# A change to a kernel

A Trainium2 kernel in raw Bass. Each change is traced through the code before it is run; then its result is given, and at the end why.

## The inputs

From the reference program:

~~~python
kernel_name = 'mk_xattn_seq_d4_seqx_r8_3c2079'
~~~

The reference program's inputs, by name, type and shape:

~~~text
x: float32 [8, 128, 256]
ctx_2048: float32 [8, 128, 256]
mask_Bx1xSxS2_ff0: float32 [8, 1, 128, 128]
mask_1x1xSxS2_fc1: float32 [1, 1, 128, 128]
mask_Bx1xSxS2_ff1: float32 [8, 1, 128, 128]
L0_xattn_Wqkv0: float32 [3072, 128]
L0_xattn_Wqkv1: float32 [3072, 128]
L0_xattn_Winj0: float32 [3072, 128]
L0_xattn_Winj1: float32 [3072, 128]
L0_xattn_Wo: float32 [128, 1024]
L0_xattn_bo: float32 [128]
L0_xattn_r_w_bias: float32 [16, 64]
L1_xattn_Wq: float32 [256, 256]
L1_xattn_bq: float32 [256]
L1_xattn_Wk: float32 [256, 64]
L1_xattn_bk: float32 [64]
L1_xattn_Wv: float32 [256, 64]
L1_xattn_bv: float32 [64]
L1_xattn_Wo: float32 [256, 256]
L1_xattn_bo: float32 [256]
L1_xattn_gamma: float32 [256]
L1_xattn_beta: float32 [256]
L2_xattn_ln1_scale: float32 [256]
L2_xattn_ln1_offset: float32 [256]
L2_xattn_wq1: float32 [256, 2048]
L2_xattn_bq1: float32 [2048]
L2_xattn_wk1: float32 [256, 2048]
L2_xattn_bk1: float32 [2048]
L2_xattn_wv1: float32 [256, 2048]
L2_xattn_bv1: float32 [2048]
L2_xattn_wo1: float32 [2048, 256]
L2_xattn_bo1: float32 [256]
L2_xattn_bias_k1: float32 [1, 1, 16, 128]
L2_xattn_bias_v1: float32 [1, 1, 16, 128]
L2_xattn_ln2_scale: float32 [256]
L2_xattn_ln2_offset: float32 [256]
L2_xattn_wq2: float32 [256, 2048]
L2_xattn_bq2: float32 [2048]
L2_xattn_wk2: float32 [256, 2048]
L2_xattn_bk2: float32 [2048]
L2_xattn_wv2: float32 [256, 2048]
L2_xattn_bv2: float32 [2048]
L2_xattn_wo2: float32 [2048, 256]
L2_xattn_bo2: float32 [256]
L2_xattn_bias_k2: float32 [1, 1, 16, 128]
L2_xattn_bias_v2: float32 [1, 1, 16, 128]
L2_xattn_ln_mlp_scale: float32 [256]
L2_xattn_ln_mlp_offset: float32 [256]
L2_xattn_w_fc1: float32 [256, 1024]
L2_xattn_b_fc1: float32 [1024]
L2_xattn_w_fc2: float32 [1024, 256]
L2_xattn_b_fc2: float32 [256]
L3_xattn_ln1_s: float32 [256]
L3_xattn_ln1_b: float32 [256]
L3_xattn_w_qkv: float32 [256, 768]
L3_xattn_b_qkv: float32 [768]
L3_xattn_w_ao: float32 [256, 256]
L3_xattn_b_ao: float32 [256]
L3_xattn_ln2_s: float32 [256]
L3_xattn_ln2_b: float32 [256]
L3_xattn_w_q: float32 [256, 256]
L3_xattn_b_q: float32 [256]
L3_xattn_w_kv: float32 [256, 512]
L3_xattn_b_kv: float32 [512]
L3_xattn_w_co: float32 [256, 256]
L3_xattn_b_co: float32 [256]
L3_xattn_ln3_s: float32 [256]
L3_xattn_ln3_b: float32 [256]
L3_xattn_w1: float32 [256, 1024]
L3_xattn_b1: float32 [1024]
L3_xattn_w2: float32 [1024, 256]
L3_xattn_b2: float32 [256]
~~~

## The kernel

This version passes the check below. Parts that the changes do not touch are left out, as marked.

~~~python
from contextlib import ExitStack
import numpy as np
import concourse.bass as bass
from concourse import mybir
F32 = mybir.dt.float32
F32R = mybir.dt.float32r
ALU = mybir.AluOpType
ACT = mybir.ActivationFunctionType
AX = mybir.AxisListType
P = 128
B = 8
D = 256
# ... lines 13 to 28 left out
class Shared:
    def __init__(self, nc, ctx, ins):
# ... lines 31 to 61 left out
        self.PT = sb("probsT", [P, 2, 1024])
# ... lines 63 to 95 left out
    def counts(self, kind, **totals):
        out = []
        for name, total in totals.items():
            if (kind, name) not in self.shared:
                self.shared[kind, name] = [self.sem(f"{kind}_{name}"), 0]
            entry = self.shared[kind, name]
            out.append(Count(*entry))
            entry[1] += total
        return out
# ... lines 105 to 108 left out
        self.sem, self.base = sem, base
def wait(e, count, value):
    if isinstance(count, Count):
        e.wait_ge(count.sem, count.base + value)
    else:
        e.wait_ge(count, value)
PAIRS = [(0, 0), (0, 1), (1, 0)]
PARTS = [(c, *pair) for c in range(KC) for pair in PAIRS]
class Layer0:
# ... lines 118 to 125 left out
    def __init__(self, g):
# ... lines 127 to 135 left out
        self.s_full = s("l0_s_banks_full")
# ... lines 137 to 147 left out
        self.t_full = s("l0_t_bank_full")
        self.pt0 = s("l0_probsT_half0_ready")
        self.pt1 = s("l0_probsT_half1_ready")
        self.c_full = s("l0_c_bank_full")
        self.ctx = s("l0_ctx_ready")
        self.acc_done = s("l0_acc_units_done")
        self.nmax = s("l0_negmax_ready")
# ... lines 155 to 181 left out
        self.PT = g.PT[:, :, :].rearrange("p n (j h l) -> p n j h l", j=2, h=2)
# ... lines 183 to 232 left out
    def pe(self, e):
# ... lines 234 to 267 left out
        def scores(n):
# ... lines 269 to 280 left out
            mm.then_inc(self.s_full, 1)
        def transposes(n, jt):
            if jt == 0:
# ... lines 284 to 287 left out
                else:
                    e.wait_ge(self.pt1, n)
# ... lines 290 to 295 left out
            mm.then_inc(self.t_full, 1)
        def context(n):
# ... lines 298 to 300 left out
            e.wait_ge(self.pt1, n + 1)
            if n >= 1:
                e.wait_ge(self.ctx, n)
            for j in range(2):
                for h in range(2):
                    mm = e.matmul(g.pC[64 * h:64 * h + 64, 0:D], self.v[:, slot, j, 64 * h:64 * h + 64],
                                  self.PT[:, n % 2, j, h, :], start=j == 0, stop=j == 1)
            mm.then_inc(self.c_full, 1)
# ... lines 309 to 372 left out
    def act(self, e):
# ... lines 374 to 395 left out
        def exps(n, h):
            e.wait_ge(self.nmax, 2 * n + h + 1)
            if n >= 4:
                e.wait_ge(self.t_full, 2 * (n - 4) + 2)
# ... lines 400 to 404 left out
        def evacuate_t(n):
            e.wait_ge(self.t_full, 2 * n + 2)
            e.activation(self.PT[:, n % 2, 1, :, :], g.pT[:, :].rearrange("p (h l) -> p h l", h=2),
                         ACT.Copy).then_inc(self.pt1, 1)
# ... lines 409 to 414 left out
        for n in range(self.N + 4):
# ... lines 416 to 420 left out
            if 0 <= n - 2 < self.N:
                evacuate_t(n - 2)
# ... lines 423 to 441 left out
    def dve(self, e):
        g = self.g
        def maxes(n, h):
            e.wait_ge(self.s_full, n + 1)
            e.tensor_reduce(self.st[:, 1, n % 4, h, :], self.S[h], AX.X, ALU.max, negate=True)\
                .then_inc(self.nmax, 1)
# ... lines 448 to 450 left out
        def evacuate_t(n):
            e.wait_ge(self.t_full, 2 * n + 1)
            e.tensor_copy(self.PT[:, n % 2, 0, :, :], g.pT[:, :].rearrange("p (h l) -> p h l", h=2))\
                .then_inc(self.pt0, 1)
        def evacuate_c(n):
            e.wait_ge(self.c_full, n + 1)
# ... lines 457 to 496 left out
        for n in range(self.N + 4):
# ... lines 498 to 500 left out
            if 0 <= n - 2 < self.N:
                evacuate_t(n - 2)
# ... lines 503 to 617 left out
class Norm:
    def __init__(self, g, x_ready, cols, split=False):
        self.g, self.x_ready, self.cols, self.split = g, x_ready, cols, split
        self.dst = g.hT
        if split:
            (self.hi, self.lo) = g.counts("norm_split", high_ready=B, low_ready=B)
        (self.stats, self.aggr, self.veps, self.rstd, self.h, self.t_full, self.done) = g.counts(
# ... lines 625 to 635 left out
    def normalise(self, e, c):
        wait(e, self.rstd, c + 1)
        if c >= 2:
            wait(e, self.t_full, c - 1)
# ... lines 640 to 642 left out
    def transposes(self, e, c, bank):
# ... lines 644 to 648 left out
        mm.then_inc(self.t_full.sem, 1)
    def evacuate(self, e, c, bank):
        wait(e, self.t_full, c + 1)
# ... lines 652 to 664 left out
    def low(self, e, c):
        for b in (2 * c, 2 * c + 1):
            wait(e, self.hi, b + 1)
            hi, lo = (self.g.split[:, 1, part, :, b * P:b * P + P] for part in range(2))
# ... lines 669 to 691 left out
        for sem, value in self.prev:
# ... lines 693 to 709 left out
        for sem, value in self.free:
# ... lines 711 to 725 left out
class Project:
    def __init__(self, g, name, prev, w_loaded, q_src, kv_src, wq, wk, wv, bq, bk, bv, groups,
# ... lines 728 to 731 left out
        (self.full, self.qk, self.vs, self.ones) = g.counts(
# ... lines 733 to 741 left out
    def sp(self, e):
        pass
    def project(self, e, which):
        n = 4 * which
        for half in range(2):
            if half == 1 and not (self.keys_ahead and which == 0):
                for sem, value in self.prev:
                    wait(e, sem, value)
            for m in range(2):
                if n >= 4:
                    wait(e, self.qk, n - 3)
                for c in range(KC):
                    mm = e.matmul(self.banks[n % 4][:, :], self.ws[which][:, c, m * P:m * P + P],
                                  self.srcs[which][:, c, half * HALF:half * HALF + HALF],
                                  start=c == 0, stop=c == KC - 1)
                mm.then_inc(self.full.sem, 1)
                n += 1
    def pe(self, e):
        for sem, value in self.half_prev + self.w_loaded:
            wait(e, sem, value)
        if not self.keys_ahead:
            self.project(e, 0)
        self.project(e, 1)
        width = self.wv.shape[2]
        for b in range(B):
            if b < 4:
                wait(e, self.qk, 5 + b)
            else:
                wait(e, self.vs, b - 3)
            for c in range(KC):
                mm = e.matmul(self.banks[b % 4][:, 0:width], self.kv_src[:, c, b * P:b * P + P],
                              self.wv[:, c, :], start=c == 0, stop=c == KC - 1)
            mm.then_inc(self.full.sem, 1)
    def evacuate(self, e, which):
        n, dst = 4 * which, (self.kT, self.qT)[which]
        for half in range(2):
            for m in range(2):
                wait(e, self.full, n + 1)
                ts = slice(half * HALF, half * HALF + HALF)
                if which == 0 and self.hd == 16:
                    for j in range(2):
                        i = e.activation(dst[:, m, j, ts], self.banks[n % 4][:, :], ACT.Identity,
                                         scale=self.g.head16[:, j:j + 1],
                                         bias=self.bs[0][:, 2 * m + j:2 * m + j + 1])
                else:
                    i = e.activation(dst[:, m, ts], self.banks[n % 4][:, :], ACT.Identity,
                                     bias=self.bs[which][:, m:m + 1])
                i.then_inc(self.qk.sem, 1)
                n += 1
    def act(self, e):
        if not self.keys_ahead:
            self.evacuate(e, 0)
        self.evacuate(e, 1)
    def dve(self, e):
        n = self.hd * self.groups
        wait(e, self.ones, 2)
        for b in range(B):
            wait(e, self.full, 8 + b + 1)
            e.tensor_tensor(self.vx[:, b, :, 0:self.hd],
                            self.banks[b % 4][:, 0:n].rearrange("p (g n) -> p g n", g=self.groups),
                            self.bv[:, 0:n].rearrange("p (g n) -> p g n", g=self.groups),
                            ALU.add).then_inc(self.vs.sem, 1)
    def pool(self, e):
        for sem, value in self.prev:
            wait(e, sem, value)
        flat = self.vx.rearrange("p b g n -> p (b g) n")
        e.memset(flat[:, :, self.hd:self.hd + 1], 1.0).then_inc(self.ones.sem, 1)
        wait(e, self.ones, 1)
        e.memset(flat[:, :, self.hd + 1:32], 0.0).then_inc(self.ones.sem, 1)
    def drained(self):
        return [(self.qk, 8), (self.vs, B), (self.ones, 2)]
class SmallHeads:
    def __init__(self, g, name, project, hd, scale, multiply, masks_ready, wo, bo, x_read, one_mask=False):
        self.g, self.hd, self.scale, self.multiply = g, hd, scale, multiply
        self.n1 = self.cross = None
        self.wo, self.bo, self.x_read, self.one_mask = wo, bo, x_read, one_mask
        self.q_ready = [(project.qk, 8), (project.vs, B), (project.ones, 2)]
        self.keys_ready = [(project.qk, 4)]
        self.masks_ready = masks_ready
        self.per_batch = 2 if hd == 8 else 1
# ... lines 822 to 836 stand in the diff
        self.km = g.km[:, :, :].rearrange("p n (j t) -> p n j t", j=4)
        self.sm = [g.sm[:, :, :].rearrange("p n t -> p (n t)")]
        self.sm += [g.E[:, 2 * i:2 * i + 2, :].rearrange("p n t -> p (n t)") for i in range(2)]
        self.PT = [g.PT[:, :, :].rearrange("p n t -> p (n t)"), g.hT[:, :, :].rearrange("p c t -> p (c t)")]
        self.oT = [g.cx_all[:, 512 * i:512 * (i + 1)] for i in range(2)]
        spare = g.bv[:, :, :] if multiply else g.amask[:, 0:4, :].rearrange("p b t -> p (b t)")
        self.cxT = spare if multiply else spare.rearrange("p (n t) -> p n t", n=2)
        self.nm = [g.st[:, 16 * i:16 * (i + 1)] for i in range(3)]
        self.rc = [g.st[:, 144 + 16 * i:160 + 16 * i] for i in range(2)]
        self.bS, self.bT, self.bC, self.bX = g.s4, g.t2, g.c1, g.x1
        self.last_use = None
    def sp(self, e):
        pass
    def unit(self, r):
        return divmod(r, self.per_batch)
    def last_of_batch(self, r):
        return 0 <= r < self.R and (r + 1) % self.per_batch == 0
    def heads(self, slot):
        return slot.rearrange("p (n t) -> p n t", t=P)
    def pool(self, e):
        g = self.g
        for sem, value in self.keys_ready:
            wait(e, sem, value)
        def mask_keys(r):
            b, m = self.unit(r)
            if r >= 3:
                wait(e, self.s_full, r - 2)
            e.tensor_tensor(self.km[:, r % 3], self.kT[:, m, b * P:b * P + P].unsqueeze(1)
                            .broadcast_to([P, 4, P]),
                            g.head8.unsqueeze(2).broadcast_to([P, 4, P]), ALU.mult)\
                .then_inc(self.keys.sem, 1)
        def add_masks(r, part):
            b = 0 if self.one_mask else self.unit(r)[0]
# ... lines 870 to 876 stand in the diff
            e.tensor_tensor(s, s, self.nm[r % 3][:, 4 * c:4 * c + 4].unsqueeze(2).broadcast_to([P, 4, P]),
                            ALU.add).then_inc(self.shifted.sem, 1)
        if not self.multiply:
            mask_keys(0)
            mask_keys(1)
        wait(e, *self.x_read)
        for b in range(B):
            e.tensor_tensor(g.x[:, b, :], g.x[:, b, :], self.bo, ALU.add).then_inc(self.xb.sem, 1)
        for sem, value in self.masks_ready:
            wait(e, sem, value)
        if self.cross:
# ... lines 888 to 901 stand in the diff
            for c in range(4):
                shift(r, c)
        if self.cross:
            for c in range(2):
                self.n1.rstd_of(e, c)
            for c in range(2):
                self.cross.norms[0].rstd_of(e, c)
    def pe(self, e):
        g = self.g
        for sem, value in self.q_ready:
            wait(e, sem, value)
        def scores(r):
            b, m = self.unit(r)
            bs = slice(b * P, b * P + P)
            if r >= 1:
                wait(e, self.scaled, self.parts * r)
            if self.multiply:
                for m in range(2):
                    for c in range(4):
                        rows = slice(32 * c, 32 * c + 32)
                        mm = e.matmul(self.bS[:, c, m * D:m * D + D], self.qT[rows, m, bs],
                                      self.kT[rows, m, :, bs], start=True, stop=True)
            else:
                wait(e, self.keys, r + 1)
                for c in range(4):
                    rows = slice(32 * c, 32 * c + 32)
                    mm = e.matmul(self.bS[:, c, :], self.qT[rows, m, bs], self.km[rows, r % 3],
                                  start=True, stop=True)
            mm.then_inc(self.s_full.sem, 1)
        def transposes(r, half):
            wait(e, self.exp, 2 * r + half + 1)
            if half == 1:
                wait(e, self.pt0, r + 1)
            elif r >= 1:
                wait(e, self.pt1, r)
            for k in range(8):
                at = (8 * half + k) * P
                mm = e.transpose(self.bT[:, k // 4, (k % 4) * P:(k % 4) * P + P],
                                 self.sm[r % 3][:, at:at + P], g.ident)
            mm.then_inc(self.t_full.sem, 1)
        def context(r):
            b, m = self.unit(r)
            wait(e, self.pt0, r + 1)
            wait(e, self.pt1, r + 1)
            if r >= 1:
                wait(e, self.ot, r)
            PT = self.PT[r % 2]
            if self.multiply:
                for c in range(4):
                    for s in range(4):
                        head, at = 8 * (s // 2) + 2 * c + s % 2, (4 * c + s) * P
                        mm = e.matmul(self.bC[32 * s:32 * s + 32, c * P:c * P + P],
                                      self.vx[:, b, head, :], PT[:, at:at + P], start=True, stop=True)
            else:
                for c in range(4):
                    mm = e.matmul(self.bC[32 * c:32 * c + 32, :], self.vx[:, b, 4 * m + c, :],
                                  PT[:, 512 * c:512 * c + 512], start=True, stop=True)
            mm.then_inc(self.c_full.sem, 1)
        def claim(after):
            if self.last_use:
                wait(e, *self.last_use)
            self.last_use = after
        def back_transposes(r):
            wait(e, self.ot, r + 1)
            claim((self.ctx, r + 1))
            for k in range(4):
                mm = e.transpose(self.bX[:, k * P:k * P + P], self.oT[r % 2][:, k * P:k * P + P], g.ident)
            mm.then_inc(self.tb_full.sem, 1)
        def normalised_transposes(b):
            wait(e, self.ctx, self.per_batch * (b + 1))
            claim((self.cx, b + 1))
            for c in range(KC):
                mm = e.transpose(self.bX[:, c * P:c * P + P], g.v[:, b, c * P:c * P + P], g.ident)
            mm.then_inc(self.ct_full.sem, 1)
        def output(b):
            claim((self.x, b + 1))
            for c in range(KC):
                mm = e.matmul(self.bX[:, 0:D], self.cxT[:, b % 2, c * P:c * P + P], self.wo[:, c, :],
                              start=c == 0, stop=c == KC - 1)
            mm.then_inc(self.o_full.sem, 1)
        for t in range(self.R + 6):
            if 0 <= t - 4 < self.R:
                back_transposes(t - 4)
            if t < self.R:
                scores(t)
            if 0 <= t - 2 < self.R:
                transposes(t - 2, 0)
            if self.last_of_batch(t - 5):
                normalised_transposes(self.unit(t - 5)[0])
            if 0 <= t - 3 < self.R:
                context(t - 3)
            if self.last_of_batch(t - 5):
                output(self.unit(t - 5)[0])
            if 0 <= t - 2 < self.R:
                transposes(t - 2, 1)
            if self.cross and t >= self.R + 2:
                self.cross.pe_key(e, t - self.R - 2)
    def act(self, e):
        g = self.g
        def exps(r, half):
            s = self.sm[r % 3]
            whole = slice(1024 * half, 1024 * half + 1024)
            wait(e, self.shifted, 4 * r + 2 * half + 2)
            e.activation(s[:, whole], s[:, whole], ACT.Exp).then_inc(self.exp.sem, 1)
        def evacuate_t(r, half):
            wait(e, self.t_full, 2 * r + half + 1)
            if r >= 2:
                wait(e, self.c_full, r - 1)
            e.activation(self.PT[r % 2][:, 1024 * half:1024 * half + 1024],
                         self.bT[:, :, :].rearrange("p n t -> p (n t)"), ACT.Copy)\
                .then_inc((self.pt0, self.pt1)[half].sem, 1)
        def evacuate_c(r):
            wait(e, self.c_full, r + 1)
            if r >= 2:
                wait(e, self.tb_full, r - 1)
            e.activation(self.oT[r % 2], self.bC[:, :], ACT.Copy).then_inc(self.ot.sem, 1)
        def evacuate_ct(b):
            wait(e, self.ct_full, b + 1)
            if b >= 2:
                wait(e, self.o_full, b - 1)
            e.activation(self.cxT[:, b % 2, :], self.bX[:, 0:D], ACT.Copy).then_inc(self.cx.sem, 1)
        if self.cross:
            self.cross.act_first(e)
        for t in range(self.R + 6):
            if self.multiply:
                if 0 <= t - 4 < self.R:
                    evacuate_c(t - 4)
                if 0 <= t - 2 < self.R:
                    exps(t - 2, 0)
                    exps(t - 2, 1)
                if self.last_of_batch(t - 5):
# ... lines 1033 to 1038 stand in the diff
                if self.last_of_batch(t - 5):
                    evacuate_ct(self.unit(t - 5)[0])
                if 0 <= t - 2 < self.R:
                    evacuate_t(t - 2, 0)
                if 0 <= t - 3 < self.R:
                    evacuate_c(t - 3)
                if 0 <= t - 1 < self.R:
                    exps(t - 1, 0)
                if 0 <= t - 2 < self.R:
                    evacuate_t(t - 2, 1)
            if self.cross and t >= self.R + 2:
                self.cross.act_key(e, t - self.R - 2)
    def dve(self, e):
        g, hd = self.g, self.hd
        for sem, value in self.masks_ready:
            wait(e, sem, value)
        def scale_and_mask(r, part=0):
            b = 0 if self.one_mask else self.unit(r)[0]
            n = 4 // self.parts
            if part == 0:
                wait(e, self.s_full, r + 1)
                if r >= 3:
                    wait(e, self.t_full, 2 * (r - 3) + 2)
            e.scalar_tensor_tensor(out=self.heads(self.sm[r % 3])[:, 4 * n * part:4 * n * (part + 1), :],
                                   in0=self.heads(self.bS[:, n * part:n * (part + 1), :]
                                                  .rearrange("p c t -> p (c t)")),
                                   scalar=self.scale,
                                   in1=g.mask[:, b, :].unsqueeze(1).broadcast_to([P, 4 * n, P]),
                                   op0=ALU.mult, op1=ALU.mult if self.multiply else ALU.add)\
                .then_inc(self.scaled.sem, 1)
# ... lines 1069 to 1086 stand in the diff
            bank = self.bX[:, :].rearrange("p (n k) -> p n k", k=32)
            e.reciprocal(self.rc[r % 2], bank[:, :, hd]).then_inc(self.rec.sem, 1)
            wait(e, self.rec, r + 1)
            e.tensor_tensor(g.v[:, b, 16 * hd * m:16 * hd * (m + 1)].rearrange("p (n d) -> p n d", d=hd),
                            bank[:, :, 0:hd], self.rc[r % 2].unsqueeze(2).broadcast_to([P, 16, hd]),
                            ALU.mult).then_inc(self.ctx.sem, 1)
        def add_x(b):
            wait(e, self.xb, b + 1)
            wait(e, self.o_full, b + 1)
# ... lines 1096 to 1113 stand in the diff
                if 0 <= t - 4 < self.R:
                    normalise(t - 4)
                if t < self.R:
                    scale_and_mask(t)
                if self.last_of_batch(t - 5):
                    add_x(self.unit(t - 5)[0])
                if t < self.R:
                    maxes(t)
            if self.cross:
                first = self.cross.norms[0]
                for c in range(2):
                    if t == self.R:
                        self.n1.statistics(e, c)
                    if t == self.R + 1 + c:
                        self.n1.finish(e, c)
                        first.statistics(e, c)
                    if t == self.R + 3 + c:
                        first.normalise(e, c)
    def drained(self):
        return [(self.x, B)]
class NormRows:
    def __init__(self, g, name, x_ready, eps, gamma, beta):
        self.g, self.x_ready, self.eps, self.gamma, self.beta = g, x_ready, eps, gamma, beta
        (self.stats, self.aggr, self.veps, self.rstd, self.scaled, self.x) = g.counts(
            "norm_rows", stats_ready=B, mean_var_ready=B, var_eps_ready=GROUPS, rstd_ready=GROUPS,
            scaled_ready=B, x_ready=B)
        self.bn = g.st[:, 64:112].rearrange("p (b k) -> p b k", b=B)
        self.mv = g.st[:, 112:128].rearrange("p (b k) -> p b k", b=B)
        self.ve = g.st[:, 128:136]
        self.rs = g.st[:, 136:144]
    def statistics(self, e, c):
        g = self.g
        row_stats(self, e, c)
        for b in (2 * c, 2 * c + 1):
            wait(e, self.aggr, b + 1)
            e.scalar_tensor_tensor(out=g.x[:, b, :], in0=g.x[:, b, :], scalar=self.mv[:, b, 0:1],
                                   in1=self.gamma, op0=ALU.subtract, op1=ALU.mult)\
                .then_inc(self.scaled.sem, 1)
    def rstd_of(self, e, c):
        row_rstd(self, e, c)
    def finish(self, e, c):
        g = self.g
        wait(e, self.rstd, c + 1)
        for b in (2 * c, 2 * c + 1):
            wait(e, self.scaled, b + 1)
            e.scalar_tensor_tensor(out=g.x[:, b, :], in0=g.x[:, b, :], scalar=self.rs[:, b:b + 1],
                                   in1=self.beta, op0=ALU.mult, op1=ALU.add).then_inc(self.x.sem, 1)
class Mlp:
    def __init__(self, g, name, norm, func, b1, b2, ins_names, w_free, between=False):
        self.g, self.norm, self.func, self.b1, self.b2 = g, norm, func, b1, b2
        self.ins_names, self.w_free, self.between = ins_names, w_free, between
        (self.w_loaded, self.xb, self.f_full, self.gelu, self.o_full, self.x) = g.counts(
            "mlp", weights_loaded=32, x_plus_bias_ready=B, hidden_in_bank=16,
            gelu_ready=16, output_in_bank=B, x_ready=B)
        self.gT = [g.big[:, 4096 * i:4096 * (i + 1)].rearrange("p (f t) -> p f t", f=8) for i in range(2)]
        self.bF = [g.acc[0], g.acc[1], g.pS[0], g.pS[1]]
        self.bO = [g.pT, g.pC]
    def sp(self, e):
        pass
    def load(self, e):
        g = self.g
        for sem, value in self.w_free:
            wait(e, sem, value)
        e.dma_start(g.w1[:, :, :], g.ins[self.ins_names[0]]).then_inc(self.w_loaded.sem, 16)
        e.dma_start(g.w2[:, :, :], g.ins[self.ins_names[1]]).then_inc(self.w_loaded.sem, 16)
    def pool(self, e):
        wait(e, self.norm.h, B)
        for b in range(B):
            e.tensor_tensor(self.g.x[:, b, :], self.g.x[:, b, :], self.b2, ALU.add)\
                .then_inc(self.xb.sem, 1)
    def pe(self, e):
        g = self.g
        wait(e, self.w_loaded, 32)
        for half in range(2):
            wait(e, self.norm.done, 4 * (half + 1))
            for f in range(8):
                n = 8 * half + f
                if n >= 4:
                    wait(e, self.gelu, n - 3)
                for c in range(KC):
# ... lines 1194 to 1229 left out
class CrossLayers:
# ... lines 1231 to 1242 left out
    def __init__(self, g, a1, n1, split, bo, norms, w_free):
# ... lines 1244 to 1256 left out
        self.s_full, self.s_free = s("l2_s_bank_full"), s("l2_s_bank_free_by_act")
        self.nmax, self.rec = s("l2_negmax_ready"), s("l2_recip_ready")
        self.norm = s("l2_probs_normalised")
        self.v_full, self.v_ready = s("l2_values_in_bank"), s("l2_values_ready")
        self.t_full, self.pt = s("l2_t_bank_full"), s("l2_probsT_ready")
        self.c_full, self.c_hi, self.ctx = s("l2_c_bank_full"), s("l2_ctx_high_ready"), s("l2_ctx_ready")
# ... lines 1263 to 1286 left out
        self.PT = g.PT[:, :, 0:D].rearrange("p n (h t) -> p n h t", h=2)
# ... lines 1288 to 1328 left out
        for sem, value in self.w_free:
# ... lines 1330 to 1355 left out
        which, h = divmod(j, 2)
# ... lines 1357 to 1374 left out
    def pe_key(self, e, n):
        if n == 0:
            for sem, value in self.split.drained():
                wait(e, sem, value)
            wait(e, self.a1.pt1, self.a1.R)
        self.project(e, self.first_keys[n])
    def pe(self, e):
        g = self.g
        issued = {"t": 0, "v": 0}
        def project_v(n):
# ... lines 1385 to 1390 left out
            if n < 2:
                wait(e, self.a1.scaled, self.a1.R)
# ... lines 1393 to 1399 left out
        def scores(n):
# ... lines 1401 to 1411 left out
            mm.then_inc(self.s_full, 1)
        def transposes(n):
# ... lines 1414 to 1419 left out
            mm.then_inc(self.t_full, 1)
            issued["t"] = n + 1
        def context(n):
# ... lines 1423 to 1428 left out
            for h in range(2):
                mm = e.matmul(g.pC[:, h * P:h * P + P], g.v[:, n % B, h * P:h * P + P],
                              self.PT[:, n % 2, h, :], start=True, stop=True)
            mm.then_inc(self.c_full, 1)
# ... lines 1433 to 1477 left out
        which, h = divmod(j, 2)
# ... lines 1479 to 1516 left out
    def act(self, e):
        g = self.g
        def exps(n):
            e.wait_ge(self.nmax, n + 1)
            if n >= 4:
                e.wait_ge(self.t_full, n - 3)
# ... lines 1523 to 1527 left out
        def evacuate_t(n):
            e.wait_ge(self.t_full, n + 1)
            e.activation(self.PT[:, n % 2], g.pT[:, 0:D].rearrange("p (h t) -> p h t", h=2),
                         ACT.Copy).then_inc(self.pt, 1)
# ... lines 1532 to 1538 left out
        for t in range(self.N):
            if t >= 1:
                evacuate_t(t - 1)
# ... lines 1542 to 1561 left out
        evacuate_t(self.N - 1)
    def dve(self, e):
# ... lines 1564 to 1570 left out
        def maxes(n):
            e.wait_ge(self.s_full, n + 1)
            e.tensor_reduce(self.st[:, 1, n % 4, :], self.bS[:, 0:2 * (P + 1)]
                            .rearrange("p (h t) -> p h t", h=2), AX.X, ALU.max, negate=True)\
                .then_inc(self.nmax, 1)
# ... lines 1576 to 1582 left out
        def evacuate_c(n):
# ... lines 1584 to 1586 left out
            e.wait_ge(self.c_full, n + 1)
# ... lines 1588 to 1654 left out
    def learnt_keys(self, e, i):
        if i >= 2:
            e.wait_ge(self.s_full, self.last_unit(i - 2) + 1)
# ... lines 1658 to 1666 left out
    def pool(self, e):
# ... lines 1668 to 1672 left out
        wait(e, self.a1.t_full, 2 * self.a1.R)
# ... lines 1674 to 1756 left out
        self.sem = g.sem(f"{name}_loaded")
    def sp(self, e):
        for sem, value in self.free:
# ... lines 1760 to 1770 left out
        self.sem = g.sem(f"{name}_amask_ready")
    def pool(self, e):
        for sem, value in self.loaded + self.free:
# ... lines 1774 to 1850 left out
        for sem, value in self.prev:
# ... lines 1852 to 1935 left out
~~~

## The check

Each version is built for the chip and then run in the instruction-level simulator with its race detector on. The run must end, and the outputs must be finite and agree with the reference within bounds. A version can fail by a data race, a semaphore race, a deadlock, NaN or inf, wrong values, a read of memory that it has not written, or a refusal by the build. The simulator fills memory that was never written with NaN and refuses most reads of bytes that still belong to an earlier tile.

## Change 1, to the kernel above

~~~diff
--- before.py
+++ after.py
@@ -822,15 +822,16 @@
         self.R = R = B * self.per_batch
         self.parts = 2 if multiply else 1
         H = self.parts
-        (self.keys, self.s_full, self.scaled, self.masked, self.masked_hi, self.nmax, self.shifted, self.exp,
+        (self.keys, self.s_full, self.scaled, self.nmax, self.shifted, self.exp,
          self.t_full, self.pt0, self.pt1, self.c_full, self.ot, self.tb_full, self.rec, self.ctx,
          self.xb, self.ct_full, self.cx, self.o_full, self.x) = g.counts(
             "small_heads", keys_masked=0 if multiply else R, scores_in_bank=R, scores_scaled=H * R,
-            low_heads_masked=16 * R if multiply else 0, high_heads_masked=16 * R if multiply else 0, negmax_ready=H * R,
+            negmax_ready=H * R,
             scores_shifted=4 * R, exp_ready=2 * R, transposed_in_bank=2 * R,
             probsT_half0_ready=R, probsT_half1_ready=R, contextT_in_bank=R, contextT_ready=R,
             context_in_bank=R, recip_ready=R, context_ready=R, x_plus_bias_ready=B,
             normalised_in_bank=B, normalisedT_ready=B, output_in_bank=B, x_ready=B)
+        self.masked = [g.counts("small_heads", **{f"masks_added_{i}": 8 * R if multiply else 0})[0] for i in range(4)]
         self.qT = project.qT
         self.kT = project.kT
         self.vx = project.vx
@@ -870,7 +871,7 @@
             wait(e, self.scaled, 2 * r + part + 1)
             e.dma_start(self.heads(self.sm[r % 3])[:, 8 * part:8 * part + 8, :],
                         g.amask[:, b, :].unsqueeze(1).broadcast_to([P, 8, P]), accum_op=ALU.add)\
-                .then_inc((self.masked, self.masked_hi)[part].sem, 16)
+                .then_inc(self.masked[2 * (r % 2) + part].sem, 16)
         def shift(r, c):
             wait(e, self.nmax, 2 * r + c // 2 + 1 if self.multiply else r + 1)
             s = self.heads(self.sm[r % 3])[:, 4 * c:4 * c + 4, :]
@@ -888,14 +889,11 @@
             self.cross.pool_first(e)
         for r in range(self.R):
             if self.multiply:
-                for part in range(2):
-                    add_masks(r, part)
-                    for c in range(2 * part, 2 * part + 2):
-                        if r >= 1:
-                            shift(r - 1, c)
-                if r == self.R - 1:
-                    for c in range(4):
-                        shift(r, c)
+                add_masks(r, 0)
+                add_masks(r, 1)
+                for k in range(r - 1, r + r // (self.R - 1)):
+                    for c in range(4 if k >= 0 else 0):
+                        shift(k, c)
                 continue
             if r + 2 < self.R:
                 mask_keys(r + 2)
@@ -1033,6 +1031,7 @@
                     evacuate_ct(self.unit(t - 5)[0])
                 if 0 <= t - 2 < self.R:
                     evacuate_t(t - 2, 0)
+                    evacuate_t(t - 2, 1)
             else:
                 if 0 <= t - 2 < self.R:
                     exps(t - 2, 1)
@@ -1069,18 +1068,12 @@
         def maxes(r, part=0):
             n = 16 // self.parts
             if self.multiply:
-                wait(e, (self.masked, self.masked_hi)[part], 16 * (r + 1))
+                wait(e, self.masked[2 * (r % 2) + part], 16 * (r // 2 + 1))
             else:
                 wait(e, self.scaled, r + 1)
             e.tensor_reduce(self.nm[r % 3][:, n * part:n * (part + 1)],
                             self.heads(self.sm[r % 3])[:, n * part:n * (part + 1), :], AX.X, ALU.max,
                             negate=True).then_inc(self.nmax.sem, 1)
-        def evacuate_t(r):
-            wait(e, self.t_full, 2 * r + 2)
-            if r >= 2:
-                wait(e, self.c_full, r - 1)
-            e.tensor_copy(self.PT[r % 2][:, 1024:2048], self.bT[:, :, :].rearrange("p n t -> p (n t)"))\
-                .then_inc(self.pt1.sem, 1)
         def normalise(r):
             b, m = self.unit(r)
             wait(e, self.tb_full, r + 1)
@@ -1096,18 +1089,14 @@
             e.tensor_tensor(g.x[:, b, :], self.bX[:, 0:D], g.x[:, b, :], ALU.add).then_inc(self.x.sem, 1)
         for t in range(self.R + 6):
             if self.multiply:
-                if 0 <= t - 3 < self.R:
-                    evacuate_t(t - 3)
+                if t < self.R:
+                    scale_and_mask(t, 0)
+                    scale_and_mask(t, 1)
                 if 0 <= t - 4 < self.R:
                     normalise(t - 4)
                 if 0 <= t - 1 < self.R:
                     maxes(t - 1, 0)
-                if t < self.R:
-                    scale_and_mask(t, 0)
-                if 0 <= t - 1 < self.R:
                     maxes(t - 1, 1)
-                if t < self.R:
-                    scale_and_mask(t, 1)
                 if self.last_of_batch(t - 5):
                     add_x(self.unit(t - 5)[0])
             else:
~~~

### Trace

1. The diff, hunk by hunk.
- `SmallHeads.__init__`: drops `masked` and `masked_hi`; adds four counts `masks_added_0..3`, total `8 * R` each when `multiply`, else 0.
- `add_masks`: the accumulating DMA increments `masked[2 * (r % 2) + part]`.
- Pool loop: both mask DMAs of r are issued, then the four shifts of r-1; the last trip also shifts r.
- `act`: `evacuate_t(t - 2, 1)` is added for `multiply`; it touches `bT`, `PT` half 1 and `pt1`.
- `maxes`: waits on the new counts at `16 * (r // 2 + 1)`.
- DVE `evacuate_t` is removed.
- DVE loop: order becomes scale 0, scale 1, normalise, maxes 0, maxes 1, `add_x`.

2. Does the unpacking still match? Left side: 6 names to `exp`, 8 from `t_full` to `ctx`, 5 from `xb` to `x`, making 19. The keywords, `keys_masked` to `x_ready`, also number 19 and keep their order. `g.counts(...)[0]` is one `Count`, which `wait` accepts and whose `.sem` the DMA uses. No printed line still names `masked_hi`. Four semaphores replace two; the total in use cannot be formed from the printed lines, and growth is two.

3. Do totals and bases agree? With `per_batch` 1, R = 8: even r are 0,2,4,6, so four increments of 16 = 64 = `8 * 8`. With R = 16 it is eight times 16 = 128 = `8 * 16`. Waits: r=0 needs 16, r=1 needs 16 on the other pair, r=6 and r=7 need 64. A later instance starts at a correct base, and an instance without `multiply` adds 0.

4. Can two DMAs in flight fill one semaphore? The Trainium skill's DMA page warns that a shared semaphore can pass early through another transfer's partial increments. The sharers are r and r+2 of the same part. DMA r+2 waits for `scaled` at `2 * (r + 2) + part + 1`. On DVE, `scale_and_mask(r + 2, ...)` is in trip t=r+2, while both `maxes(r, ...)` waits are in trip t=r+1. For r=0: `maxes(0,0)` and `maxes(0,1)` pass their waits of 16 in trip 1, before scale(2) in trip 2 can raise `scaled` to 5. DMAs 0 and 1 may be in flight together, but their parities differ. The early scaling is therefore matched by the parity split, and no foreign increment can meet a wait.

5. Pool loop by hand, R=8. r=0: `range(-1, 0)` gives k=-1 with zero shifts. r=1: `range(0, 1)` shifts 0. r=4 shifts 3. r=7: `7 // 7` = 1, `range(6, 8)` shifts 6 and 7. Every unit gets four shifts once, in order, so `shifted` ends at 32 = `4 * R`.

6. Is `sm` overwritten early? scale(3) writes `sm[0]` and waits `t_full` 2, the completion of transposes(0,1), which waited for exp(0). scale(7) writes `sm[1]` after `t_full` 10, unit 4's second half. Part 1 follows part 0 on DVE and needs no separate wait, because part 0's wait already covers all reads of unit r-3. The mask DMA targets slot r while shifts touch slot (r-1)%3 and maxes use their own slot. `nm[r % 3]` is rewritten by maxes(r) after scale(r), whose `t_full` wait implies exp(r-3) and hence all shifts of r-3. At r=3 this closes through `t_full` 2.

7. The ACT evacuation. `evacuate_t(r, 1)` waits `t_full` 2r+2, and for r>=2 `c_full` r-1, so context(r-2) has finished with `PT[r % 2]`. `bT` banks: transposes(r,1) waits `pt0` r+1 and transposes(r+1,0) waits `pt1` r+1, so TensorE never writes while ACT reads. Who touched `g.PT` or `g.hT` before r=0,1? ACT already writes half 0 there; half 1 now comes from the same engine behind a later TensorE completion. `pt1` gets R increments, all from ACT. The output is fp32 in SBUF with a PSUM source, legal for ScalarE.

8. Which waits left with DVE `evacuate_t`? In trip t it waited `t_full` 2(t-3)+2 and `c_full` t-4. For t<R, scale(t) keeps the first. For normalise(t-4), `tb_full` t-3 comes from back_transposes(t-4) in PE trip t, later than context(t-4) and transposes(t-3,1) in PE trip t-1. That also holds in the tail: t=10 normalises 6 after `tb_full` 7. `maxes(7)` in trip 8 follows scale(7), covering its `nm` slot.

9. Deadlock through the added ACT call? Trip 5: ACT does evacuate_c(1), exps(3), evacuate_ct(0), evacuate_t(3,0), evacuate_t(3,1). The last needs `t_full` 8, at the end of PE trip 5. PE before it: back_transposes(1) needs `ot` 2, first on ACT; scores(5) needs `scaled` 10 from DVE trip 4; transposes(3,0) needs `exp` 7 from exps(3) in ACT trip 5, before both evacuations, and `pt1` 3 from ACT trip 4; normalised_transposes(0) needs `ctx` 2 from DVE trip 5; context(2) needs `pt1` 3 and `ot` 2; output(0) needs `cx` 1, before both evacuations on ACT; transposes(3,1) needs `pt0` 4 from evacuate_t(3,0). None awaits `pt1` 4.

10. DVE trip 5: scale(5) needs `s_full` 6, which PE issues before its wait for `ctx` 2, and `t_full` 6 from PE trip 4. normalise(1) needs `tb_full` 2, available. maxes(4) needs mask DMA 4, from Pool r=4 after scale(4). add_x(0) needs output(0), which needs only ACT and PE work above. Exps(3) on ACT need Pool's shift(3) at r=4, behind DMA issue for unit 4 and `nmax` 8 from DVE trip 4. No ring forms.

11. First and last trips. Pool r=1 needs scale(1), which needs scores(1), which needs `scaled` 2; shift(0) then needs maxes(0), after scale(1) in DVE trip 1. At r=7, shift(7) needs maxes(7) in DVE trip 8, behind normalise(4), whose back transpose is in PE trip 8 and needs ACT evacuate_c(4), first in ACT trip 8. ACT trip 7 needs exps(5) only, supplied by shift(5) at Pool r=6. This closes too.

12. Do later stages see completion? The first key projection (`pe_key`) waits `a1.pt1` at R, still reached. `drained` gives x at B; output of the last batch follows the last context, which waited `pt1` R. Values are unchanged: each half is copied, masked, shifted and summed as named.

13. No fault stands. The riskiest new access is mask DMA r+2 sharing a semaphore with r; it closes through the `self.masked[2 * (r % 2) + part]` wait in `maxes(r)`, before scale(r+2) on DVE. The forecast is a pass; unseen users of the removed names and the semaphore total are the remaining risk.

Verdict before the run: it passes the check (chance of passing: 91 in 100).

### Result

The version passed the check. It also gave the right result on a Trainium2 chip.

## Why change 1 passed

A near version failed with a semaphore race:

~~~text
SemaphoreRace: Pool (I-18117) increments semaphore 150:small_heads_low_heads_masked from 16 to 32 and is not ordered after DVE (I-16884)'s wait for it >= 16, which can be met by Pool (I-18113) (incremented it to 16) and also by this update: on hardware the wait may pass after either.
~~~

From that version to this one (the hunks that bear on the fault; one other is left out):

~~~diff
--- before.py
+++ after.py
@@ -823,13 +823,14 @@
         self.parts = 2 if multiply else 1
         H = self.parts
-        (self.keys, self.s_full, self.scaled, self.masked, self.masked_hi, self.nmax, self.shifted, self.exp,
+        (self.keys, self.s_full, self.scaled, self.nmax, self.shifted, self.exp,
          self.t_full, self.pt0, self.pt1, self.c_full, self.ot, self.tb_full, self.rec, self.ctx,
          self.xb, self.ct_full, self.cx, self.o_full, self.x) = g.counts(
             "small_heads", keys_masked=0 if multiply else R, scores_in_bank=R, scores_scaled=H * R,
-            low_heads_masked=16 * R if multiply else 0, high_heads_masked=16 * R if multiply else 0, negmax_ready=H * R,
+            negmax_ready=H * R,
             scores_shifted=4 * R, exp_ready=2 * R, transposed_in_bank=2 * R,
             probsT_half0_ready=R, probsT_half1_ready=R, contextT_in_bank=R, contextT_ready=R,
             context_in_bank=R, recip_ready=R, context_ready=R, x_plus_bias_ready=B,
             normalised_in_bank=B, normalisedT_ready=B, output_in_bank=B, x_ready=B)
+        self.masked = [g.counts("small_heads", **{f"masks_added_{i}": 8 * R if multiply else 0})[0] for i in range(4)]
         self.qT = project.qT
         self.kT = project.kT
@@ -871,5 +872,5 @@
             e.dma_start(self.heads(self.sm[r % 3])[:, 8 * part:8 * part + 8, :],
                         g.amask[:, b, :].unsqueeze(1).broadcast_to([P, 8, P]), accum_op=ALU.add)\
-                .then_inc((self.masked, self.masked_hi)[part].sem, 16)
+                .then_inc(self.masked[2 * (r % 2) + part].sem, 16)
         def shift(r, c):
             wait(e, self.nmax, 2 * r + c // 2 + 1 if self.multiply else r + 1)
@@ -1071,5 +1069,5 @@
             n = 16 // self.parts
             if self.multiply:
-                wait(e, (self.masked, self.masked_hi)[part], 16 * (r + 1))
+                wait(e, self.masked[2 * (r % 2) + part], 16 * (r // 2 + 1))
             else:
                 wait(e, self.scaled, r + 1)
~~~

The easiest place to break is the pair of mask DMAs that may now both be pending. DVE runs `scale_and_mask(t, 0)` and `scale_and_mask(t, 1)` before `maxes(t - 1, 0)`. So `scaled` can release unit 1's mask DMAs before DVE has passed its wait for unit 0's.

The near version's message shows the cost with one semaphore per part. Pool I-18117 raises `small_heads_low_heads_masked` from 16 to 32, unordered after DVE I-16884's wait for 16. Those are likely `add_masks(1, 0)` and `maxes(0, 0)`, with I-18113 likely `add_masks(0, 0)`.

Here `self.masked[2 * (r % 2) + part]` gives units 0 and 1 different semaphores, and `maxes` waits on that entry for `16 * (r // 2 + 1)`. The next user is unit r+2. Its DMA waits for `scaled` at `2 * (r + 2) + part + 1`, which DVE reaches in trip r+2, after `maxes(r, part)` passed its wait in trip r+1. For part 0 of unit 2 that is `scaled` 5.

The rule comes from the message: a later increment that can also meet a wait must be ordered after it, or after the increments that the wait counted. The DMA skill page adds that transfers in flight sharing a semaphore can fill each other's count. The kernel before the change kept the single semaphore safe by running `maxes(t - 1, part)` before `scale_and_mask(t, part)`.

The trace in hindsight. The forecast was right. Step 4 decided it: it names units r and r+2 as the sharers, allows DMAs 0 and 1 in flight together, and closes the reuse through `scaled` 5 behind both unit 0 waits. That is exactly the gap in the near version. Step 3's totals hold on recount: four increments of 16 make 64, and the last waits are 64.

The run settles, for the simulator's inputs, the semaphore total left open in step 2, the unseen users of removed names in step 13, and the deadlock walk of steps 9 to 11. The separate chip run gave the right result there. Step 12 on later stages rests partly on left-out lines.

To carry over. When a reorder lets the next unit's DMA be released before the current unit's wait has passed, check that the two use different semaphores, unless the next unit's increments are ordered after those that the wait counts, and that each semaphore's next increment is gated by something the waiting engine does after that wait or by the increments that the wait counted.
